# A change to a kernel

A Trainium2 kernel in raw Bass. Each change is traced through the code before it is run; then its result is given, and at the end why.

## The inputs

From the reference program:

~~~python
kernel_name = 'mk_hybrid_d1_jaxref_r8_90fca9'
~~~

The reference program's inputs, by name, type and shape:

~~~text
L0_attn_a_x: float32 [4, 1024, 128]
L0_attn_a_omega_proj_w: float32 [2016, 128]
L0_attn_a_omega_proj_b: float32 [2016]
L0_attn_a_omega_out_w: float32 [128, 64]
L0_attn_a_omega_out_b: float32 [128]
L0_attn_a_vq_proj_in_w: float32 [64, 128]
L0_attn_a_vq_proj_in_b: float32 [64]
L0_attn_a_vq_proj_out_w: float32 [128, 64]
L0_attn_a_vq_proj_out_b: float32 [128]
L0_attn_a_codebook: float32 [32, 64]
L0_attn_a_omega_mix: float32 []
L0_attn_a_vq_mix: float32 []
L0_attn_a_norm_w: float32 [128]
L0_attn_b_Wq: float32 [16, 8, 128]
L0_attn_b_bq: float32 [16, 8]
L0_attn_b_Wk: float32 [16, 8, 128]
L0_attn_b_bk: float32 [16, 8]
L0_attn_b_Wv: float32 [16, 8, 128]
L0_attn_b_bv: float32 [16, 8]
L0_attn_b_Wo: float32 [128, 128]
L0_attn_b_bo: float32 [128]
L0_ffn_router_w: float32 [8, 128]
L0_ffn_w1: float32 [8, 128, 256]
L0_ffn_w2: float32 [8, 256, 128]
~~~

## The kernel

This version passes the check below. Parts that the changes do not touch are left out, as marked.

~~~python
from contextlib import ExitStack
import concourse.bass as bass
from concourse import mybir
ALU = mybir.AluOpType
ACT = mybir.ActivationFunctionType
AX = mybir.AxisListType
F32 = mybir.dt.float32
F32R = mybir.dt.float32r
I32 = mybir.dt.int32
U32 = mybir.dt.uint32
SP, PE = mybir.EngineType.SP, mybir.EngineType.PE
P = 128
B, L, D = 4, 1024, 128
TPB = L // P
BLK = 512
NBLK = B * L // BLK
TPK = BLK // P
# ... lines 18 to 27 left out
STEPS = 2 * TPB
# ... lines 29 to 43 left out
SEND = 2 * TPB
# ... lines 45 to 49 left out
AHEAD = 13
# ... lines 51 to 103 left out
def hybrid_layer(nc, a, out):
    AR, DR = bank_order()
    ctx = ExitStack()
    with ctx:
# ... lines 108 to 120 left out
        PB = sb("PB", [P, 3, HG, BLK])
# ... lines 122 to 148 left out
        hTa = PB[:].rearrange("p a j n -> p (a j n)")
# ... lines 150 to 259 left out
        six = ps("six", [P, 6, BLK])
        big, s1 = six[:, 0:4], six[:, 4:6]
        sm = six[:, 2:6].rearrange("p (r a) n -> p r (a n)", a=2)
        acc = ps("acc", [P, BLK])
        misc = ps("misc", [P, BLK])
        act_banks = (six[:, 0, :], six[:, 1, :], misc[:])
        S = {n: sem(n) for n in (
# ... lines 267 to 273 left out
            "cbb_ready", "a2_done", "a2_sq", "t_ready", "x1_ready",
# ... lines 275 to 284 left out
        G_ = S.__getitem__
# ... lines 286 to 324 left out
        def bank_a2(n):
            return six[:, n, :] if n < 6 else acc[:] if n == 6 else six[:, 3, :]
# ... lines 327 to 329 left out
        def rows_bank(f, b):
            return six[:, 3, :] if f and b < 3 else misc[:]
        def route_bank(f, b):
            return six[:, 0, :] if f == 0 and b == 0 else s1[:, 1, :]
# ... lines 334 to 340 left out
        def routed_beside(f, s):
# ... lines 342 to 344 left out
            for b, first in ((3, 5),) if f == 0 else ((2, -9), (3, 7)):
                if 0 <= s - first <= 15:
                    yield b, s - first
        @block.sync
        def _(sp):
# ... lines 350 to 368 left out
            def empty_lines(b):
                sp.dma_start(xs[b].rearrange("(r p) d -> p r d", p=P),
                             empty.rearrange("p (o d) -> p o d", o=1).broadcast_to([P, RT, D])
                             ).then_inc(G_(f"emptied{b}"), 16)
            sp.wait_ge(G_("empty_ready"), 1)
            empty_lines(0)
            for hv in range(2):
                sp.wait_ge(G_("par_taken"), 4 * (hv + 1))
                for b in range(B):
                    sp.dma_start(Ub[hv * 32:(hv + 1) * 32, b, :],
                                 par_buf[hv][b:b + 1, :].rearrange("o (i j) -> o i j", j=OD)
                                 ).then_inc(G_("ub_loaded"), 16)
            sp.wait_ge(G_("ub_loaded"), 32 * B)
            sp.dma_start(w1s[:].rearrange("p (e h) -> p e h", e=E),
                         a["w1"].rearrange("e d h -> d e h")).then_inc(G_("w1_loaded"), 16)
            sp.dma_start(w2s[:], a["w2"].rearrange("e (c h) d -> h (e c) d", c=CH)).then_inc(G_("w2_loaded"), 16)
            for b in range(1, B):
                empty_lines(b)
            def load_lines(f, b):
                n = sparse_index(f, b)
                sp.wait_ge(G_(f"sent{b}"), 16 * SEND * (f + 1))
                if n >= 2:
                    sp.wait_ge(G_("lines_turned"), RGROUPS * (n - 1))
                for g in range(RGROUPS):
                    if n:
                        sp.wait_ge(G_(f"line{g}"), 16 * n)
                    if f and b == 0 and g == 0:
                        sp.wait_ge(G_("act_filled"), AR["exp", STEP1 - STEPS - 1, HG - 1] + 1)
                    if f and b == 0 and g == 4:
                        sp.wait_ge(G_("act_filled"), len(AR))
                    t = slice(TG * g, min(RT, TG * (g + 1)))
                    sp.dma_start(lines_in[b][:, t, :], xs[b].rearrange("(r p) d -> p r d", p=P)[:, t, :]
                                 ).then_inc(G_(f"line{g}"), 16)
            def keep_lines(f, b, g):
                n = RGROUPS * sparse_index(f, b) + g
                sp.wait_ge(G_("yg_stored"), n + 1)
                t = slice(TG * g, min(RT, TG * (g + 1)))
                sp.dma_start(yd[b].rearrange("(r p) d -> p r d", p=P)[:, t, :],
                             ys[:, n % 3, 0:(t.stop - t.start) * D].rearrange("p (r d) -> p r d", d=D)
                             ).then_inc(G_(f"kept{n % 3}"), 16)
            ov = out.rearrange("b (p u i) d -> p b u (i d)", p=P, u=2)
            def store(b, u):
                sp.dma_start(ov[:, ds(b, 1), u, :], x[:, ds(b * L + u * BLK, BLK)]
                             .rearrange("p (o n) -> p o n", o=1)).then_inc(G_("out_stored"), 16)
            for f in range(2):
                load_lines(f, 0)
                for m in range(RGROUPS * B):
                    if m % RGROUPS == RGROUPS - 3 and m // RGROUPS + 1 < B:
                        load_lines(f, m // RGROUPS + 1)
                    if m:
                        keep_lines(f, *divmod(m - 1, RGROUPS))
                keep_lines(f, B - 1, RGROUPS - 1)
            for b in range(B):
                for u in range(2):
                    sp.wait_ge(G_("mixed"), mixed_count(1, b, u))
                    store(b, u)
            sp.wait_ge(G_("out_stored"), 16 * NBLK)
        @block.gpsimd
        def _(pl):
            pl.memset(ones[:], 1.0).then_inc(G_("fills_done"), 1)
            pl.memset(empty, 0.0).then_inc(G_("empty_ready"), 1)
            pl.wait_ge(G_("fills_done"), 1)
            pl.tensor_copy(ones_r[:], ones[:]).then_inc(G_("fills_done"), 1)
            pl.wait_ge(G_("cst_loaded"), 16)
            pl.wait_ge(G_("wqk_loaded"), 48)
            step = Chain(pl, G_("tri_step"))
            half_sums = (turned[:, 0:P], turned[:, P:2 * P])
            step(pl.tensor_copy(half_sums[0], ident))
            for k in range(7):
                old, new, w = half_sums[k % 2], tri[:] if k == 6 else half_sums[1 - k % 2], 1 << k
                pl.tensor_copy(new[:, 0:w], old[:, 0:w])
                ins = pl.tensor_tensor(new[:, w:P], old[:, w:P], old[:, 0:P - w], ALU.add)
                if k < 6:
                    step(ins)
            ins.then_inc(G_("tri_ready"), 1)
            def send(f, b, first=0, last=TPB):
                if first == 0 and f and b == 0:
                    pl.wait_ge(*places_known(f, b))
                elif first == 0:
                    pl.wait_ge(G_("dest_ready"), beside_index(f, b) + 1)
                if f == 0:
                    pl.wait_ge(G_(f"emptied{b}"), 16)
                for i in range(first, last):
                    for k in range(2):
                        pl.indirect_dma_start(xs[b], bass.IndirectOffsetOnAxis(ap=dest[:, b, k, i:i + 1], axis=0),
                                              hbs[:, b, i, :], None).then_inc(G_(f"sent{b}"), 16)
            def fetch(f, b, i):
                for k in range(2):
                    pl.indirect_dma_start(lines_back[b][:, k, i, :], None, yd[b],
                                          bass.IndirectOffsetOnAxis(ap=dest[:, b, k, i:i + 1], axis=0)
                                          ).then_inc(G_(f"back{b}{i // TPK}"), 16)
            def fetch_start(f, b):
                wait_kept(pl, f, b)
                for sent in ((0, 1), (), (2, 3), ())[b]:
                    pl.wait_ge(G_(f"sent{sent}"), 16 * SEND * (f + 1))
                if b == 3:
                    pl.wait_ge(G_("mixed"), mixed_count(f, 0, 1))
            def fetch_batch(f, b):
                fetch_start(f, b)
                for i in range(TPB):
                    fetch(f, b, i)
            def residual_add(n):
                pl.wait_ge(G_("t_ready"), n + 1)
                pl.tensor_tensor(x[:, n * BLK:(n + 1) * BLK], x[:, n * BLK:(n + 1) * BLK], tA[:, n % 2, :],
                                 ALU.add).then_inc(G_("x1_ready"), 1)
            def low_part(kind, n):
                pl.wait_ge(*h_copied(kind, n))
                pl.tensor_tensor(hTl[:, ds((n % 4) * BLK, BLK)], hf_block(n), hTh[:, ds((n % 4) * BLK, BLK)]
                                 .bitcast(F32), ALU.subtract).then_inc(G_("hlo_ready"), 1)
            def hf_block(n):
                return VH[:, ds(1024 + (n % 2) * BLK, BLK)]
            def early_rows(f, b):
                pl.wait_ge(G_("scale_ready"), 1)
                for c in range(TPB):
                    ins = pl.tensor_scalar(hbs[:, b, c, :], x[:, b * L + c * D:b * L + (c + 1) * D],
                                           mv[:, c, 0:1], rs[:, c:c + 1], ALU.subtract, ALU.mult)
                    if c % TPK == TPK - 1:
                        ins.then_inc(G_("rows_early"), 1)
            wq4 = wqf.rearrange("p (a g c) -> p a g c", a=2, g=NG)
            for s, (hi, lo) in enumerate(((wqh, wql), (wkh, wkl))):
                pl.tensor_copy(hi[:], wq4[:, s]).then_inc(G_("wqk_split"), 1)
                pl.wait_ge(G_("wqk_split"), 2 * s + 1)
                pl.tensor_tensor(lo[:], wq4[:, s], hi[:].bitcast(F32), ALU.subtract).then_inc(G_("wqk_split"), 1)
            for n in range(6):
                residual_add(n)
            send(0, 0)
            for n in range(6, NBLK):
                residual_add(n)
            send(0, 1)
            pl.wait_ge(G_("wqk_split"), 4)
            pl.memset(Vg[:], 0.0).then_inc(G_("pool_zeroed"), 1)
            pl.wait_ge(G_("pool_zeroed"), 1)
            pl.memset(Vg[:, :, :, :, DH:DH + 1], 1.0).then_inc(G_("pool_zeroed"), 1)
            send(0, 2)
            fetch_batch(0, 0)
            send(0, 3)
            fetch_start(0, 1)
            for i in range(TPK):
                fetch(0, 1, i)
            def bias_block(n):
                pl.wait_ge(G_("h_ready"), norm_count(n))
                xb = x[:, ds(n * BLK, BLK)].rearrange("p (t c) -> p t c", c=D)
                pl.tensor_tensor(xb, xb, cbb[:].rearrange("p (o c) -> p o c", o=1).broadcast_to([P, TPK, D]),
                                 ALU.add).then_inc(G_("x_biased"), 1)
            def group_values(g):
                v = Vst.rearrange("p (t h d) -> p t h d", t=TPB, d=DH)[:, :, HG * g:HG * (g + 1), :]
                pl.tensor_tensor(Vg[:, g % 2, :, :, 0:DH], v, one.broadcast_to([P, TPB, HG, DH]), ALU.mult).then_inc(G_("vg_ready"), 1)
            def split_out(G, task):
                if G == 0:
                    pl.wait_ge(G_("qkp_taken"), task + 1)
                else:
                    pl.wait_ge(*act_taken("proj", G, task))
                dst = (Q if task % 2 else K)[:, G % NG, (task // 2) * BLK:(task // 2 + 1) * BLK]
                mask = nmq if task % 2 else nmk
                pl.tensor_tensor(tr[:, task % 2, :], qf[:, task % 2, :], mask.broadcast_to([P, BLK]), ALU.mult
                                 ).then_inc(G_("high_masked"), 1)
                pl.wait_ge(G_("high_masked"), 4 * G + task + 1)
                pl.tensor_tensor(dst, qf[:, task % 2, :], tr[:, task % 2, :].bitcast(F32), ALU.add
                                 ).then_inc(G_("qk_split"), 1)
            link = Chain(pl, G_("pool_step"))
            mixing = Chain(pl, G_("mix_step"))
            def mix_results(b, u, k):
                pl.wait_ge(G_(f"back{b}{u}"), 16 * TPB)
                pl.wait_ge(G_("weights_ready"), b - 1)
                half = slice(TPK * u, TPK * (u + 1))
                y = lines_back[b][:, k, half, :]
                xh = x[:, ds(b * L + u * BLK, BLK)].rearrange("p (i d) -> p i d", d=D)
                mixing(pl.tensor_tensor(y, y, pw[:, b, k, half].rearrange("p (i o) -> p i o", o=1)
                                        .broadcast_to([P, TPK, D]), ALU.mult))
                ins = pl.tensor_tensor(xh, xh, y, ALU.add)
# ... lines 539 to 663 left out
        def _(act):
# ... lines 665 to 684 left out
            def first_turned(n):
                act.wait_ge(G_("lnt_done"), ln_count(0, n))
                act.activation(hTa[:, n * BLK:(n + 1) * BLK], bank_a1(n), ACT.Copy,
# ... lines 688 to 852 left out
        def _(dve):
# ... lines 854 to 995 left out
            def rms_apply(n, blocks, scale=rs):
                for k in range(blocks):
# ... lines 998 to 1005 left out
                    ins.then_inc(G_("t_ready"), 1)
# ... lines 1007 to 1110 left out
            def add_results(f, b, u, parts=(0, 1)):
                dve.wait_ge(G_(f"back{b}{u}"), 16 * TPB * (f + 1))
# ... lines 1113 to 1284 left out
            for s in range(STEP0, STEP1):
                G, kk = divmod(s, STEPS)
                b, g = divmod(G, NG)
                first = (s + AHEAD) % STEPS
# ... lines 1289 to 1293 left out
                if first in (7, 15) and s < STEP1 - AHEAD:
                    merge_maxima(s, first // 8)
# ... lines 1296 to 1311 left out
        def _(pe):
# ... lines 1313 to 1382 left out
            def second_rows(n):
                if n == NBLK - 1:
                    pe.wait_ge(G_("t_ready"), 4)
                if n >= 6:
                    second_offset(n)
                for i in range(TPK):
                    T = n * TPK + i
                    ins = pe.matmul(bank_a2(n)[:, i * D:(i + 1) * D], hTa[:, T * P:(T + 1) * P], Mg[:, n // 2, :],
                                    start=False, stop=(i == TPK - 1), skip_group_check=True)
                ins.then_inc(G_("a2_done"), 1)
            def three(dst, wh, wl, hoff, width=BLK):
                hh, hl = hTh[:, ds(hoff, width)], hTl[:, ds(hoff, width)]
# ... lines 1395 to 1405 left out
            def router(bank, rows, first=0, last=TPB):
                for i in range(first, last):
                    ins = pe.matmul(bank[:, i * E:(i + 1) * E], rows[:, i * P:(i + 1) * P], rwf[:], start=True, stop=True)
                return ins
            def batch_router(f, b, halves=(0, 1)):
                for u in halves:
                    pe.wait_ge(G_("rows_stored"), 2 * beside_index(f, b) + u + 1)
                    if u == 0 and (f or b):
                        pe.wait_ge(G_("dest_ready"), beside_index(f, b))
                    elif u == 0:
                        pe.wait_ge(G_("t_ready"), 1)
                    ins = router(route_bank(f, b)[:, 64:64 + TPB * E], hfs, TPK * u, TPK * (u + 1))
                if u:
                    ins.then_inc(G_("lgs_done"), 1)
# ... lines 1420 to 1434 left out
            def find_experts(f, b, g):
                pe.wait_ge(*places_known(f, b))
                _, experts = nc.values_load_multi_w_load_instructions(
# ... lines 1438 to 1442 left out
                n = RGROUPS * sparse_index(f, b) + g
                pe.wait_ge(G_(f"line{g}"), 16 * (sparse_index(f, b) + 1))
                if n:
                    pe.wait_ge(G_("lines_stored"), n)
                for i in range(min(TG, RT - TG * g)):
                    r = TG * g + i
                    ins = pe.transpose(line_bank[:, i * P:(i + 1) * P], lines_in[b][:, r, :], ident)
                ins.then_inc(G_("lines_turned"), 1)
            def lines_hidden(f, b, q):
                n = PAIRS * sparse_index(f, b) + q
                group = RGROUPS * sparse_index(f, b) + q // 2
                pe.wait_ge(G_("lines_stored"), group + 1)
                if n >= 2:
                    pe.wait_ge(G_("rlp_done"), n - 1)
                for r in range(2 * q, min(RT, 2 * q + 2)):
                    ins = pe.matmul(big[:, n % 2, r % 2 * HID:(r % 2 + 1) * HID],
                                    hTs[:, group % 2, r % TG * P:(r % TG + 1) * P], w1s[:, ds(expert_at[b, r], HID)],
                                    start=True, stop=True)
                ins.then_inc(G_("hidp_done"), 1)
            def units_turned(f, b, q):
                n = PAIRS * sparse_index(f, b) + q
                pe.wait_ge(G_("rlp_done"), n + 1)
                if n:
                    pe.wait_ge(G_("sqp_done"), n)
                for k in range(CH * min(2, RT - 2 * q)):
                    ins = pe.transpose(unit_bank[:, k * P:(k + 1) * P], rls[:, n % 2, k * P:(k + 1) * P], ident)
                ins.then_inc(G_("unitp_turned"), 1)
            def lines_result(f, b, q):
                n = PAIRS * sparse_index(f, b) + q
                group = RGROUPS * sparse_index(f, b) + q // 2
                pe.wait_ge(G_("sqp_done"), n + 1)
                if q % 2 == 0 and group >= 2:
                    pe.wait_ge(G_("yg_stored"), group - 1)
                if f and group == RGROUPS * B:
                    pe.wait_ge(G_("acc_stored"), 8 * B)
                for r in range(2 * q, min(RT, 2 * q + 2)):
                    for c in range(CH):
                        at = (r % 2 * CH + c) * P
                        ins = pe.matmul(result_bank(group)[:, r % TG * D:(r % TG + 1) * D], sqs[:, n % 3, at:at + P],
                                        w2f[:, ds(expert_at[b, r] + c * D, D)],
                                        start=(c == 0), stop=(c == CH - 1))
                ins.then_inc(G_("yp_done"), 1)
            def experts(f):
                find_experts(f, 0, 0)
                turn_lines(f, 0, 0)
                find_experts(f, 0, 1)
                for s in range(PAIRS * B):
                    b, q = divmod(s, PAIRS)
                    if q % 2 == 0 and s + 2 < PAIRS * B:
                        turn_lines(f, *divmod(s // 2 + 1, RGROUPS))
                    elif q % 2 and s + 3 < PAIRS * B:
                        find_experts(f, *divmod((s + 3) // 2, RGROUPS))
                    lines_hidden(f, b, q)
                    if s:
                        units_turned(f, *divmod(s - 1, PAIRS))
                    if s >= 2:
                        lines_result(f, *divmod(s - 2, PAIRS))
                    for route, k in routed_beside(f, s):
                        if k in (5, 6):
                            turn_rows(f, route, k - 5)
                        elif k in (7, 8):
                            batch_router(f, route, (k - 7,))
                        elif k in (12, 13):
                            batch_rank(f, route, (k - 12,))
                    if f and s in (0, 1, 3, 5, 6, 8):
                        attention_end((0, 1, 3, 5, 6, 8).index(s))
                    if not f and s in (33, 36):
                        if s == 36:
                            pe.wait_ge(*h_copied(2, 0))
                        ln_transpose(2, (s - 33) // 3, misc[:]).then_inc(G_("lnt_done"), 1)
                    elif not f and s in (41, 43, 45, 46):
                        task = (41, 43, 45, 46).index(s)
                        if task == 0:
                            pe.wait_ge(*h_copied(2, 1))
                            pe.wait_ge(G_("wqk_split"), 4)
                        if task % 2 == 0:
                            pe.wait_ge(G_("hlo_ready"), low_count(2, task // 2))
                        if task:
                            pe.wait_ge(G_("qkp_taken"), task)
                        project(0, task, misc[:]).then_inc(G_("qkp_done"), 1)
                units_turned(f, B - 1, PAIRS - 1)
                for q in (PAIRS - 2, PAIRS - 1):
                    lines_result(f, B - 1, q)
            def experts_begin():
                for n in range(NBLK - 1):
                    second_rows(n)
                pe.wait_ge(G_("attw_loaded"), 64)
                pe.wait_ge(G_("vq_loaded"), 13 * 16)
                pe.matmul(misc[0:1, 256:256 + D], bvc[:], woT[:], start=True, stop=False)
                pe.matmul(misc[0:1, 256:256 + D], ones[0:1, 0:1], row[0:1, 2, :], start=False, stop=True
                          ).then_inc(G_("cbr_done"), 1)
                pe.wait_ge(G_("cbr_taken"), 1)
                pe.matmul(misc[:, 0:D], ones[0:1, :], cbrow, start=True, stop=True).then_inc(G_("cbb_done"), 1)
                pe.wait_ge(G_("cbb_ready"), 1)
                for u in range(2):
                    turn_rows(0, 0, u)
                pe.wait_ge(G_("wqk_loaded"), 48)
                batch_router(0, 0)
                second_rows(NBLK - 1)
                batch_rank(0, 0)
                for u in range(2):
                    turn_rows(0, 1, u)
                batch_router(0, 1)
                batch_rank(0, 1)
                pe.wait_ge(G_("w1_loaded"), 16)
                pe.wait_ge(G_("w2_loaded"), 16)
            def routed_late(kk):
                if kk == 6:
                    pe.wait_ge(*max_taken("max", STEP1 - AHEAD - 1, 1))
                if kk in (6, 7, 9, 10):
                    turn_rows(1, kk // 9 + 1, (6, 7, 9, 10).index(kk) % 2)
                if kk in (7, 8):
                    batch_router(1, 1, (kk - 7,))
                elif kk in (10, 11):
                    batch_rank(1, 1, (kk - 10,))
                elif kk in (13, 14):
                    batch_router(1, 2, (kk - 13,))
            def attention_end(e):
                if e == 0:
                    pe.wait_ge(G_("acc_stored"), 8 * B)
                    turn_output(misc[:]).then_inc(G_("ot_done"), 1)
                elif e == 1:
                    pe.wait_ge(G_("o_normed"), 1)
                    output_transpose(0, misc[:]).then_inc(G_("obt_done"), 1)
                elif e == 2:
                    pe.wait_ge(G_("obt_stored"), 1)
                    output_transpose(1, misc[:]).then_inc(G_("obt_done"), 1)
                elif e == 3:
                    pe.wait_ge(G_("obt_stored"), 2)
                    output_times_wo(0, misc[:]).then_inc(G_("wo_done"), 1)
                elif e == 4:
                    pe.wait_ge(G_("x_added"), 1)
                    output_times_wo(1, misc[:]).then_inc(G_("wo_done"), 1)
                elif e == 5:
                    pe.wait_ge(G_("x_added"), 2)
            def project(G, task, bank):
                wh, wl = ((wkh, wkl), (wqh, wql))[task % 2]
                g, block = G % NG, 2 * (G // NG) + task // 2
                return three(bank, wh[:, g, :], wl[:, g, :], (block % 4) * BLK)
            def values(r, bank):
                for i in range(TPK):
                    ins = pe.matmul(bank[:, i * P:(i + 1) * P], hf[:, r, i * P:(i + 1) * P], wvT[:],
                                    start=True, stop=True)
                return ins
            def turn_maxima(slot):
                for i in range(TPK):
                    ins = pe.transpose(slot[:, i * P:(i + 1) * P], MX[:, i, :], ident)
                return ins
            def turn_output(slot):
                for t in range(TPK):
                    ins = pe.transpose(slot[:, t * P:(t + 1) * P], accS[:, t * P:(t + 1) * P], ident)
                return ins
            def output_transpose(r, bank):
                for t in range(TPK):
                    ins = pe.transpose(bank[:, t * P:(t + 1) * P], ob[:, TPK * r + t, :], ident)
                return ins
            def output_times_wo(r, slot):
                for t in range(TPK):
                    c = (TPK * r + t) * P
                    ins = pe.matmul(slot[:, t * P:(t + 1) * P], oT2[:, c:c + P], woT[:], start=True, stop=True)
                return ins
            def free_bank(*key):
                n = AR[key]
                if n >= ACT_BANKS:
                    pe.wait_ge(G_("act_taken"), n - ACT_BANKS + 1)
                return act_banks[n % ACT_BANKS]
            def free_slot(*key):
                n = DR[key]
                if n >= 2:
                    pe.wait_ge(G_("max_taken"), n - 1)
                return sm[:, n % 2, :]
            def scores(s, j):
                G, kk = divmod(s, STEPS)
                u, t = divmod(kk, TPB)
                bank = free_bank("exp", s, j)
                if j == 0 and t == 0:
                    pe.wait_ge(G_("q_shifted"), 2 * G + u + 1)
                rows = slice(RB * j, RB * (j + 1))
                pe.matmul(bank, K[rows, G % NG, t * P:(t + 1) * P], Q[rows, G % NG, u * BLK:(u + 1) * BLK],
                          start=True, stop=True).then_inc(G_("act_filled"), 1)
            def first_pass(s, i):
                G, kk = divmod(s + AHEAD, STEPS)
                t, th = divmod(kk, 2)
                if kk == 0 and i == 0:
                    pe.wait_ge(G_("qk_split"), 4 * G + 4)
                slot = free_slot("max", s, i)
                for c in range(2):
# ... lines 1630 to 1777 left out
~~~

## The check

Each version is built for the chip and then run in the instruction-level simulator with its race detector on. The run must end, and the outputs must be finite and agree with the reference within bounds. A version can fail by a data race, a semaphore race, a deadlock, NaN or inf, wrong values, a read of memory that it has not written, or a refusal by the build. The simulator fills memory that was never written with NaN and refuses most reads of bytes that still belong to an earlier tile.

## Change 1, to the kernel above

~~~diff
--- before.py
+++ after.py
@@ -449,10 +449,14 @@
                 if f == 0:
                     pl.wait_ge(G_(f"emptied{b}"), 16)
                 for i in range(first, last):
+                    if i > first + 1:
+                        pl.wait_ge(G_(f"sent{b}"), 16 * (SEND * f + 2 * i - 2))
                     for k in range(2):
                         pl.indirect_dma_start(xs[b], bass.IndirectOffsetOnAxis(ap=dest[:, b, k, i:i + 1], axis=0),
                                               hbs[:, b, i, :], None).then_inc(G_(f"sent{b}"), 16)
             def fetch(f, b, i):
+                if i % TPK > 1:
+                    pl.wait_ge(G_(f"back{b}{i // TPK}"), 16 * (TPB * f + 2 * (i % TPK) - 2))
                 for k in range(2):
                     pl.indirect_dma_start(lines_back[b][:, k, i, :], None, yd[b],
                                           bass.IndirectOffsetOnAxis(ap=dest[:, b, k, i:i + 1], axis=0)
~~~

### Trace

1. Hunk 1, `send`: for `i > first + 1` the Pool queue gets `pl.wait_ge(G_(f"sent{b}"), 16 * (SEND * f + 2 * i - 2))` before the two scatters of token tile i. It touches semaphores `sent0..3` only. Hunk 2, `fetch`: for `i % TPK > 1` a wait on `back{b}{i // TPK}` for `16 * (TPB * f + 2 * (i % TPK) - 2)`. No buffer, shape or index changes.

2. Constants: P = 128 and L = 1024, so TPB = 8; BLK = 512, so TPK = 4; SEND = 16. One `send` over i = 0..7 issues 16 scatters, each adding 16, so `sent{b}` ends at 256 for f = 0 and 512 for f = 1. One half of `fetch` issues 4 * 2 = 8 gathers, so `back{b}{u}` rises by 128 per layer, which matches `16 * TPB * (f + 1)` in `add_results`.

3. Can an added wait ask for more than has been issued? `send(0, 0)`: i = 0 and 1 issue four scatters without a wait (up to 64). At i = 2 the wait is 16 * 2 = 32, with 64 issued. At i = 4 it is 96, with 128 issued. At i = 7 it is 192, with 224 issued. For f = 1, i = 2 asks for 16 * 18 = 288, with 256 + 64 = 320 issued. With a nonzero `first`, i is absolute, so earlier pieces of the batch count too. Every target is reachable by DMAs already issued, and those DMAs wait on nothing. No hang arises here.

4. The same question for `fetch`: i % 4 = 2 asks for 32 with 64 issued, i % 4 = 3 asks for 64 with 96 issued; for f = 1 the values are 160 and 192, with 192 and 224 issued. `fetch(0, 1, i)` for i in 0..3 uses `back10` and fits the same count. The calls for other batches in the omitted lines are not printed, so their order is left open. The printed ones are reachable.

5. Does the wait have a single set of increments that can meet it? Take `send(0, 0)` at i = 2. Scatters d0, d1 (i = 0) and d2, d3 (i = 1) are all outstanding, all on `sent0`, and the wait is `>= 32`. It is meant to say that d0 and d1 have landed. Nothing printed waits between the issue of d1 and of d2 and d3.

6. Is completion on the Pool queue in issue order, so that 32 means d0 and d1? The Trainium skill's DMA page says that the semaphore counts up to 16 engines that finish independently, and that when two DMAs in flight share one semaphore a wait for the earlier one's total can be filled by the later one's early engine completions; it asks for one semaphore per in-flight slot. It also states that two DMAs on the same queue are not ordered by that queue, and that nothing orders DMAs across the 16 engines. So 32 can be met by parts of d0..d3 in any mix. Different increments can meet this wait.

7. Middle and last trips: at i = 4 the target is 96 and eight scatters have been issued. The wait at i = 3 (64 of 96) does not prove d0..d3 complete, for the same reason, so the ambiguity persists to i = 7 (192 of 224). In `fetch`, 32 of 64 and 64 of 96 on `back00` have the same form.

8. Does the unchanged code use partial totals on a shared semaphore? `load_lines` waits for `16 * SEND * (f + 1)`, the whole batch; `add_results` and `mix_results` wait for the whole half; `line{g}` is waited to its full previous total before its next DMA; stores rotate over `kept{n % 3}`. Each of these waits is satisfied only by every increment issued up to it. The added waits are of a new kind.

9. Does any data depend on the new waits? Scatter sources `hbs` and indices `dest` are still guarded by the old waits, and readers of `xs` and `lines_back` still wait for full totals. An early release only issues the next scatter sooner, as before. Values and memory ordering therefore stay as they were; the defect lies in the semaphore alone.

10. Weighing: no deadlock, no data race and no changed values follow. The fault met first should be at `send(0, 0)`, i = 2, where `sent0 >= 32` stands against four unordered scatters worth 64. The race detector is expected to report a semaphore race there. The remaining doubt is whether it treats DMAs of one Pool queue as completing in order.

Verdict before the run: it fails with a semaphore race (chance of passing: 17 in 100).

### Result

The version failed with a semaphore race.

~~~text
SemaphoreRace: Pool (I-380) waits for semaphore $170 sent0 >= 32, which can be met by Pool (I-368) (incremented it to 16), Pool (I-371) (incremented it to 32) and also by Pool (I-374) (incremented it to 48), Pool (I-377) (incremented it to 64): on hardware the wait may pass after either.
~~~

## Trying a fix

Steps 5 and 6 found it: I-368 and I-371 are tile 0's scatters, I-374 and I-377 tile 1's, all open at `sent0 >= 32`. Step 7 names the twin in `fetch`. A repair must wait for every increment issued; doing so at even tiles keeps the four-DMA bound.

~~~diff
--- before.py
+++ after.py
@@ -450,12 +450,12 @@
                     pl.wait_ge(G_(f"emptied{b}"), 16)
                 for i in range(first, last):
-                    if i > first + 1:
-                        pl.wait_ge(G_(f"sent{b}"), 16 * (SEND * f + 2 * i - 2))
+                    if i > first and i % 2 == 0:
+                        pl.wait_ge(G_(f"sent{b}"), 16 * (SEND * f + 2 * i))
                     for k in range(2):
                         pl.indirect_dma_start(xs[b], bass.IndirectOffsetOnAxis(ap=dest[:, b, k, i:i + 1], axis=0),
                                               hbs[:, b, i, :], None).then_inc(G_(f"sent{b}"), 16)
             def fetch(f, b, i):
-                if i % TPK > 1:
-                    pl.wait_ge(G_(f"back{b}{i // TPK}"), 16 * (TPB * f + 2 * (i % TPK) - 2))
+                if i % TPK == 2:
+                    pl.wait_ge(G_(f"back{b}{i // TPK}"), 16 * (TPB * f + 4))
                 for k in range(2):
                     pl.indirect_dma_start(lines_back[b][:, k, i, :], None, yd[b],
~~~

In `send(0, 0)` the waits become 64, 128 and 192 at i = 2, 4 and 6, each equal to all that has been issued; in `fetch` the wait is 64 of 64, or 192 of 192 for f = 1. Later increments are issued after the wait, so none can stand in. The targets are reachable. The remaining risk is a left-out call that takes the tiles of a batch out of ascending order, which would break the count; that seems unlikely. Chance of passing: 88 in 100.

The patched version passed the check.

The run passed, though not on a chip, and confirms the two hunks together; neither was tested alone. The patch cures the fault but gives up the sliding overlap: each wait drains both tiles. "must wait for every increment issued" is too strong: separate semaphores would also do. "keeps the four-DMA bound" fails in `fetch_batch`: i = 4 and 5 start a new semaphore unwaited, so eight gathers can be open. The forecast's remark on left-out calls is a guess.

## Why change 1 failed

By the Trainium skill's DMA page, DMAs in flight on one semaphore can fill each other's count, and their queue does not order completions. Before the change the printed waits on DMA semaphores in `load_lines` and `add_results` took whole totals. In the printed lines no data relies on the throttle, since passing early only issues the next DMA sooner; so only the checker objects, although the ambiguity is real on the chip.

The trace in hindsight. Steps 5 and 6 decided it and hold. The result settles the doubt in step 10 for this wait: the checker does not take the increments that DMAs of one Pool queue in flight make to `sent0` as landing in order. Step 4 left the unprinted `fetch` calls open, and step 9 speaks for the printed readers; neither carries the verdict. The `fetch` form of step 7 is not in the message. The patched version mends it too, but no run shows whether that wait alone would have been reported.

To carry over. When a wait asks for a partial total on a semaphore that later DMAs in flight also raise, count what may have been issued by then: if it exceeds the target, and the surplus is ordered neither after the wait nor after the completions that the wait counts, the wait does not say which DMAs have landed.
